# A change to a kernel

A Trainium2 kernel in raw Bass. Each change is traced through the code before it is run; then its result is given, and at the end why.

## The inputs

From the reference program:

~~~python
kernel_name = 'mk_dlrm_tower_d1_rec_r8_031a1e'
~~~

The reference program's inputs, by name, type and shape:

~~~text
dense_ctx: float32 [1024, 16]
ids: int32 [1024, 16]
tbl_0: float32 [1000, 256]
tbl_1: float32 [1250, 256]
tbl_2: float32 [1250, 256]
tbl_3: float32 [1000, 256]
tbl_4: float32 [1000, 256]
tbl_5: float32 [1000, 256]
tbl_6: float32 [1250, 256]
tbl_7: float32 [12500, 256]
tbl_8: float32 [1000, 256]
tbl_9: float32 [1250, 256]
tbl_10: float32 [12500, 256]
tbl_11: float32 [1250, 256]
tbl_12: float32 [12500, 256]
tbl_13: float32 [12500, 256]
tbl_14: float32 [12500, 256]
tbl_15: float32 [12500, 256]
W_top1: float32 [64, 512]
b_top1: float32 [512]
W_top2: float32 [512, 256]
b_top2: float32 [256]
W_top3: float32 [256, 1]
L0_rec_Ws: float32 [3, 16, 256]
L0_rec_bs: float32 [3, 16]
~~~

## The kernel

This version passes the check below.

~~~python
from contextlib import ExitStack
import concourse.bass as bass
from concourse import mybir
ALU = mybir.AluOpType
ACT = mybir.ActivationFunctionType
F32 = mybir.dt.float32
I32 = mybir.dt.int32
AX_X = mybir.AxisListType.X
P = 128
B = 1024
F = 16
E = 256
HALVES = E // P
FE = HALVES * P
TILES = B // P
STEPS = F // 2
LAYERS = 3
CTX = 16
H_IN = LAYERS * F + CTX
H1 = 512
H2 = 256
MAIN = [4 * j for j in range(STEPS)]
RING = sum(MAIN[:STEPS - 1])
SLOT = [sum(MAIN[:j]) if j < STEPS - 1 else MAIN[1] + MAIN[2] for j in range(STEPS)]
GROUP = 4
GROUP_SLOT = [SLOT[j] + GROUP * i for j in range(STEPS) for i in range(MAIN[j] // GROUP)]
ROUNDS = len(GROUP_SLOT) // 4
ROUND_STEP = [min(j for j in range(STEPS) if sum(MAIN[:j + 1]) >= 4 * GROUP * (r + 1)) for r in range(ROUNDS)]
DIAG_ROUND = ROUNDS - 2
ODD_ROUND = ROUNDS + 1
N_ROUND = ROUNDS + 2
BANKS = 5
BANK_OF_PRODUCTS = [(0, 0), (0, 1), (1, 0), (1, 1), (2, 0), (2, 1), (3, 1)]
BANK_ROUND = [1, 3, 6, 7, ODD_ROUND]
BANK_COLS = [GROUP * P] * 4 + [2 * P]
SUM_SLOTS = sum(BANK_COLS) // P
POOL_G_FIRST = [0] * STEPS
POOL_G = [0, 0, 1, 1, 2, 2, 3, 2]
POOL_G_LAST = [0, 1, 2, 3, 3, 4, 4, 4]
GATHERED_AT = [[], [], [0], [1, 2], [3], [4], [], [5, 6, 7]]
N_DVE = STEPS
N_POOL = sum(g > 0 for g in POOL_G)
XBANKS = 4
ACC_OF_BANK = [0, 1, 1, 0, 1]
ACC_OF_PT = 0
SETUP_STEPS = 10
SHARED = 6
def pool_features(t):
    if isinstance(t, int) and t in (0, TILES - 1):
        return POOL_G_LAST if t else POOL_G_FIRST
    return POOL_G
def pool_count(t, j):
    if isinstance(t, int) and t == 0:
        return 0
    return N_POOL * (t - 1) + sum(g > 0 for g in pool_features(t)[:j + 1])
def place(r):
    return r if r < DIAG_ROUND else r + 1
def rounds_of(slots):
    return [i // 4 for i, first in enumerate(GROUP_SLOT) if any(first <= s < first + GROUP for s in slots)]
def last_round(slots, before=ROUNDS):
    return place(max(r for r in rounds_of(slots) if r < before))
def build(nc, dense_ctx, ids, tables, W_top1, b_top1, W_top2, b_top2, W_top3, Ws, bs, out):
    with ExitStack() as ctx:
        def sb(name, shape, dt=F32):
            return ctx.enter_context(nc.sbuf_tensor(name, shape, dt))
        def ps(name, shape, dt=F32):
            return ctx.enter_context(nc.psum_tensor(name, shape, dt))
        def sem(name):
            return ctx.enter_context(nc.semaphore(name))
        idx = sb("idx", [P, 2, F], I32)
        rows = sb("rows", [P, F, E])
        xt = sb("xt", [P, 2, F, FE])
        prod = sb("prod", [P, RING, FE])
        diag = sb("diag", [P, F, FE])
        odd = sb("odd", [P, STEPS, FE])
        relu0 = sb("relu0", [P, SUM_SLOTS, P])
        pt = sb("pt", [P, GROUP * P])
        y = sb("y", [P, 2, F // 4, F // 2, 4 * F])
        h = sb("h", [P, 2, P])
        ident = sb("ident", [P, P])
        fold = sb("fold", [P, 2 * F])
        z0_part = sb("z0_part", [P, P])
        second = sb("second", [P, 1])
        w_rows = sb("w_rows", [LAYERS * F, E])
        w0 = sb("w0", [P, HALVES, 2, 2 * F])
        w0_half = sb("w0_half", [P, HALVES, 2 * F])
        w12 = sb("w12", [P, HALVES, 2 * F])
        bias_all = sb("bias_all", [P, LAYERS * F])
        bias_masked = sb("bias_masked", [P, F])
        bias0 = sb("bias0", [P, 1])
        bias0_2nd = sb("bias0_2nd", [P, 1])
        bias_bank = sb("bias_bank", [P, 3])
        vec_rows = sb("vec_rows", [8, P])
        vec = sb("vec", [P, 8])
        w1 = sb("w1", [H_IN, H1])
        w2 = sb("w2", [P, H1 // P, H2])
        h_t = sb("h_t", [H_IN, P])
        hid1 = sb("hid1", [P, H1 // P, P])
        hid2 = sb("hid2", [P, H2 // P, P])
        score = sb("score", [1, B])
        x_ps = [ps(f"x_ps{i}", [P, 2, FE]) for i in range(XBANKS)]
        acc = [ps(f"acc{i}", [P, GROUP * P]) for i in range(2)]
        p_ps = ps("p_ps", [P, F // 4, 2, F, 4])
        mlp = ps("mlp", [P, H1])
        late_banks = [bank[:, :, :].rearrange("p f e -> p (f e)") for bank in x_ps[1:4]]
        idx_loaded = [sem(f"idx_loaded{i}") for i in range(2)]
        ctx_loaded = [sem(f"ctx_loaded{i}") for i in range(2)]
        weights_loaded = sem("weights_loaded")
        rows_landed = [sem(f"rows_landed{j}") for j in range(STEPS)]
        zeroed = sem("zeroed")
        ident_ready = sem("ident_ready")
        setup_turned = sem("setup_turned")
        setup_copied = sem("setup_copied")
        setup_step = sem("setup_step")
        turned = sem("turned")
        copied = sem("copied")
        squared = sem("squared")
        dve_mult = sem("dve_mult")
        pool_mult = sem("pool_mult")
        odd_mult = sem("odd_mult")
        rounds_done = sem("rounds_done")
        projected = sem("projected")
        relued = sem("relued")
        pt_copied = sem("pt_copied")
        z0_summed = sem("z0_summed")
        z0_copied = sem("z0_copied")
        z0_folded = sem("z0_folded")
        z0_ready = sem("z0_ready")
        p_ready = sem("p_ready")
        y_ready = sem("y_ready")
        y_summed = sem("y_summed")
        y_shared = sem("y_shared")
        h_turned = sem("h_turned")
        h_copied = sem("h_copied")
        hid1_ready = sem("hid1_ready")
        hid1_relued = sem("hid1_relued")
        hid2_ready = sem("hid2_ready")
        hid2_relued = sem("hid2_relued")
        zero_ready = sem("zero_ready")
        score_ready = sem("score_ready")
        score_copied = sem("score_copied")
        out_written = sem("out_written")
        ids_t = ids.rearrange("(t p) f -> t p f", p=P)
        ctx_t = dense_ctx.rearrange("(t p) c -> t p c", p=P)
        def need(eng, semaphore, value):
            if not isinstance(value, int) or value > 0:
                eng.wait_ge(semaphore, value)
        def over_tiles(eng, tile):
            for t in range(3):
                tile(t, t % 2)
            with eng.Fori(0, (TILES - 4) // 2) as pair:
                tile(2 * pair + 3, 1)
                tile(2 * pair + 4, 0)
            tile(TILES - 1, (TILES - 1) % 2)
        def loads(t, parity):
            return 8 * (t - parity) + 16
        def scaled(t, layer, half, i):
            if is_last(t):
                return 4 * t + 3 * (layer - 1) + (3 if half else 2 if i >= F // 4 else 1)
            return 4 * t + 2 * (layer - 1) + half + 1
        def slots_of(j, features, others):
            return [SLOT[j] + 2 * j * f + g for f in features for g in others]
        def free_slots(eng, t, j, slots):
            if j == STEPS - 1:
                eng.wait_ge(rounds_done, N_ROUND * t + last_round(slots, before=ROUNDS - 2) + 1)
            elif not is_first(t):
                eng.wait_ge(rounds_done, N_ROUND * (t - 1) + last_round(slots) + 1)
        def is_first(t):
            return isinstance(t, int) and t == 0
        def is_last(t):
            return isinstance(t, int) and t == TILES - 1
        def exists(t):
            return not isinstance(t, int) or 0 <= t < TILES
        def mlp_bank(t):
            if isinstance(t, int) and t >= TILES - 3:
                return late_banks[t - (TILES - 3)]
            return mlp
        def tower(t, c):
            if is_last(t):
                return (late_banks[2], late_banks[0], acc[0], acc[1])[c][:, 0:P]
            return mlp_bank(t)[:, c * P:(c + 1) * P]
        def chunks(t, n, c):
            return n * t + (c + 1 if is_last(t) else n)
        block = ctx.enter_context(nc.Block())
        @block.sync
        def _(sp):
            sp.dma_start(idx[:, 0, :], ids_t[0]).then_inc(idx_loaded[0], 16)
            sp.dma_start(idx[:, 1, :], ids_t[1]).then_inc(idx_loaded[1], 16)
            sp.dma_start(w_rows[:, :], Ws.rearrange("l o e -> (l o) e")).then_inc(weights_loaded, 16)
            sp.dma_start(vec_rows[0:4, :], b_top1.rearrange("(c p) -> c p", p=P)).then_inc(weights_loaded, 16)
            sp.dma_start(vec_rows[4:6, :], b_top2.rearrange("(c p) -> c p", p=P)).then_inc(weights_loaded, 16)
            sp.dma_start(vec_rows[6:8, :], W_top3.rearrange("(c p) o -> c (p o)", p=P)).then_inc(weights_loaded, 16)
            sp.dma_start(bias_all[:, :], bs.rearrange("l o -> (l o)").partition_broadcast(P)).then_inc(weights_loaded, 16)
            sp.dma_start(w1[:, :], W_top1).then_inc(weights_loaded, 16)
            sp.dma_start(w2[:, :, :], W_top2.rearrange("(c p) n -> p c n", p=P)).then_inc(weights_loaded, 16)
            sp.dma_start(h[:, 0, LAYERS * F:H_IN], ctx_t[0]).then_inc(ctx_loaded[0], 16)
            sp.dma_start(h[:, 1, LAYERS * F:H_IN], ctx_t[1]).then_inc(ctx_loaded[1], 16)
            def load_idx(t, parity):
                sp.wait_ge(turned, STEPS * (t - 1))
                sp.dma_start(idx[:, parity, :], ids_t[t]).then_inc(idx_loaded[parity], 16)
            def load_ctx(t, parity):
                sp.wait_ge(h_turned, t - 1)
                sp.dma_start(h[:, parity, LAYERS * F:H_IN], ctx_t[t]).then_inc(ctx_loaded[parity], 16)
            load_idx(2, 0)
            load_idx(3, 1)
            with sp.Fori(0, TILES // 2 - 2) as pair:
                for parity in range(2):
                    load_idx(2 * pair + 4 + parity, parity)
                    load_ctx(2 * pair + 2 + parity, parity)
            load_ctx(TILES - 2, 0)
            load_ctx(TILES - 1, 1)
            sp.wait_ge(score_copied, TILES)
            sp.dma_start(out.rearrange("b o -> o b"), score[:, :]).then_inc(out_written, 16)
            sp.wait_ge(out_written, 16)
        @block.gpsimd
        def _(pool):
            pool.memset(ident[:, :], 0.0).then_inc(zeroed, 1)
            pool.wait_ge(zeroed, 1)
            pool.affine_select(out=ident[:, :], in_=ident[:, :], compare_op=ALU.not_equal, fill=1.0,
                               base=0, pattern=[[-1, P]], channel_multiplier=1).then_inc(ident_ready, 1)
            def gather(parity, j):
                for f in (2 * j, 2 * j + 1):
                    pool.indirect_dma_start(
                        out=rows[:, f, :], out_offset=None, in_=tables[f],
                        in_offset=bass.IndirectOffsetOnAxis(ap=idx[:, parity, f:f + 1], axis=0),
                    ).then_inc(rows_landed[j], 16)
            def multiply(t, parity, j):
                pool.wait_ge(copied, STEPS * t + j + 1)
                n = pool_features(t)[j]
                free_slots(pool, t, j, slots_of(j, (0, 1), range(n)))
                new_x = xt[:, parity, 2 * j:2 * j + 2, :]
                old_x = xt[:, parity, 0:n, :]
                out_ = prod[:, SLOT[j]:SLOT[j] + MAIN[j], :].rearrange("p (f g) e -> p f g e", f=2)[:, :, 0:n, :]
                if n == 1:
                    pool.tensor_tensor(out_[:, :, 0, :], old_x.to_broadcast([P, 2, FE]), new_x,
                                       ALU.mult).then_inc(pool_mult, 1)
                else:
                    pool.tensor_tensor(out_, old_x.unsqueeze(1).to_broadcast([P, 2, n, FE]),
                                       new_x.unsqueeze(2).to_broadcast([P, 2, n, FE]),
                                       ALU.mult).then_inc(pool_mult, 1)
            def multiply_odd(t, parity):
                pool.wait_ge(copied, STEPS * t + STEPS)
                need(pool, rounds_done, N_ROUND * t)
                by_pair = xt[:, parity, :, :].rearrange("p (j two) e -> p j two e", two=2)
                pool.tensor_tensor(odd[:, :, :], by_pair[:, :, 0, :], by_pair[:, :, 1, :],
                                   ALU.mult).then_inc(odd_mult, 1)
            def tile(t, parity):
                for j in range(STEPS):
                    if j == 2 and exists(t + 1):
                        pool.wait_ge(idx_loaded[1 - parity], loads(t + 1, 1 - parity))
                    if pool_features(t)[j]:
                        multiply(t, parity, j)
                    if j == STEPS - 1 and not is_first(t):
                        multiply_odd(t, parity)
                    if exists(t + 1):
                        for g in GATHERED_AT[j]:
                            if is_first(t):
                                pool.wait_ge(turned, g + 1)
                            gather(1 - parity, g)
                if is_first(t):
                    multiply_odd(t, parity)
            pool.wait_ge(idx_loaded[0], 16)
            for j in range(STEPS):
                gather(0, j)
            over_tiles(pool, tile)
        @block.scalar
        def _(act):
            act.wait_ge(setup_step, 2)
            act.wait_ge(setup_turned, 1)
            for half in range(HALVES):
                turned_w = mlp[:, half * 64:half * 64 + LAYERS * F]
                act.copy(w0[:, half, 0, 0:F], turned_w[:, 0:F])
                act.copy(w0[:, half, 1, F:2 * F], turned_w[:, 0:F])
                act.mul(w0_half[:, half, 0:F], turned_w[:, 0:F], 0.5)
                act.copy(w12[:, half, :], turned_w[:, F:3 * F])
            act.copy(vec[:, :], mlp[:, P:P + 8]).then_inc(setup_copied, 1)
            def features(t, parity, j):
                act.wait_ge(turned, STEPS * t + j + 1)
                if j == 0 and exists(t - 2):
                    act.wait_ge(projected, t - 1)
                    act.wait_ge(odd_mult, t - 1)
                act.copy(xt[:, parity, 2 * j:2 * j + 2, :], x_ps[j % XBANKS][:, :, :]).then_inc(copied, 1)
            def squares(t, parity, q):
                if q == 0:
                    need(act, rounds_done, N_ROUND * (t - 1) + DIAG_ROUND + 1 if exists(t - 1) else 0)
                act.wait_ge(copied, STEPS * t + 2 * q + 2)
                act.activation(diag[:, 4 * q:4 * q + 4, :], xt[:, parity, 4 * q:4 * q + 4, :],
                               ACT.Square).then_inc(squared, 1)
            def relu_bank(t, k):
                act.wait_ge(rounds_done, N_ROUND * t + BANK_ROUND[k] + 1)
                if k == 0 and exists(t - 1):
                    act.wait_ge(z0_summed, t)
                n = BANK_COLS[k] // P
                act.activation(relu0[:, GROUP * k:GROUP * k + n, :].rearrange("p n b -> p (n b)"),
                               acc[ACC_OF_BANK[k]][:, 0:BANK_COLS[k]], ACT.Relu,
                               bias=bias_bank[:, max(k - 2, 0):max(k - 2, 0) + 1], scale=2.0).then_inc(relued, 1)
            def copy_pt(t):
                act.wait_ge(projected, t + 1)
                need(act, p_ready, t)
                act.copy(pt[:, :], acc[ACC_OF_PT][:, :]).then_inc(pt_copied, 1)
            def copy_z0_part(t):
                act.wait_ge(z0_summed, t + 1)
                act.copy(z0_part[:, :], mlp[:, 0:P]).then_inc(z0_copied, 1)
            def copy_z0(t, parity):
                act.wait_ge(z0_folded, t + 1)
                act.wait_ge(ctx_loaded[parity], loads(t, parity))
                act.copy(h[:, parity, 0:F], mlp[:, 0:F]).then_inc(z0_ready, 1)
            def sum_layer(t, parity, layer, half, outputs=F // 2):
                for i in range(outputs):
                    if i == 0 or is_last(t) and half == 0 and i == F // 4:
                        act.wait_ge(y_ready, scaled(t, layer, half, i))
                    o = layer * F + half * (F // 2) + i
                    last = act.activation(y[:, half, :, i, :], y[:, half, :, i, :], ACT.Relu,
                                          bias=bias_all[:, o:o + 1], accum_out=h[:, parity, o:o + 1])
                last.then_inc(y_summed, 1)
            def copy_h(t):
                act.wait_ge(h_turned, t + 1)
                act.copy(h_t[:, :], tower(t, 0)[0:H_IN, :]).then_inc(h_copied, 1)
            def relu_hid1(t):
                for c in range(H1 // P):
                    act.wait_ge(hid1_ready, chunks(t, H1 // P, c))
                    act.activation(hid1[:, c, :], tower(t, c), ACT.Relu,
                                   bias=vec[:, c:c + 1]).then_inc(hid1_relued, 1)
            def relu_hid2(t):
                for c in range(H2 // P):
                    act.wait_ge(hid2_ready, chunks(t, H2 // P, c))
                    act.activation(hid2[:, c, :], tower(t, c), ACT.Relu,
                                   bias=vec[:, 4 + c:5 + c]).then_inc(hid2_relued, 1)
            def copy_score(t):
                act.wait_ge(score_ready, t + 1)
                act.copy(score[:, bass.ts(t, P)], tower(t, 2)[0:1, :]).then_inc(score_copied, 1)
            def tile(t, parity):
                one, two, three = exists(t - 1), exists(t - 2), exists(t - 3)
                other = 1 - parity
                features(t, parity, 3)
                features(t, parity, 4)
                if three:
                    copy_h(t - 3)
                if one:
                    relu_bank(t - 1, 2)
                if two:
                    sum_layer(t - 2, parity, 1, 1)
                features(t, parity, 5)
                if three:
                    relu_hid1(t - 3)
                if one:
                    relu_bank(t - 1, 3)
                features(t, parity, 6)
                if one:
                    relu_bank(t - 1, 4)
                features(t, parity, 7)
                if three:
                    relu_hid2(t - 3)
                squares(t, parity, 0)
                if three:
                    copy_score(t - 3)
                if two:
                    sum_layer(t - 2, parity, 2, 0)
                if exists(t + 1):
                    features(t + 1, other, 0)
                squares(t, parity, 1)
                if one:
                    copy_z0_part(t - 1)
                relu_bank(t, 0)
                if two:
                    sum_layer(t - 2, parity, 2, 1)
                if one:
                    copy_z0(t - 1, other)
                if exists(t + 1):
                    features(t + 1, other, 1)
                copy_pt(t)
                squares(t, parity, 2)
                if exists(t + 1):
                    features(t + 1, other, 2)
                relu_bank(t, 1)
                squares(t, parity, 3)
                if one:
                    sum_layer(t - 1, other, 1, 0)
            def finish(t, parity):
                other = 1 - parity
                relu_bank(t, 2)
                sum_layer(t - 1, other, 1, 1, F // 2 - SHARED)
                copy_h(t - 2)
                relu_bank(t, 3)
                relu_bank(t, 4)
                relu_hid1(t - 2)
                sum_layer(t - 1, other, 2, 0)
                sum_layer(t - 1, other, 2, 1, F // 2 - SHARED)
                relu_hid2(t - 2)
                copy_h(t - 1)
                sum_layer(t, parity, 1, 0)
                sum_layer(t, parity, 1, 1, F // 2 - SHARED)
                copy_score(t - 2)
                relu_hid1(t - 1)
                sum_layer(t, parity, 2, 0)
                relu_hid2(t - 1)
                sum_layer(t, parity, 2, 1, F // 2 - SHARED)
                copy_score(t - 1)
                copy_h(t)
                relu_hid1(t)
                relu_hid2(t)
                copy_score(t)
            for j in range(3):
                features(0, 0, j)
            act.wait_ge(setup_step, SETUP_STEPS)
            over_tiles(act, tile)
            finish(TILES - 1, (TILES - 1) % 2)
        @block.vector
        def _(dve):
            dve.memset(w0[:, :, :, :], 0.0).then_inc(setup_step, 1)
            dve.memset(w0_half[:, :, :], 0.0).then_inc(setup_step, 1)
            dve.memset(h[:, :, H_IN:P], 0.0)
            dve.memset(fold[:, F:2 * F], 0.0)
            steps = [2]
            def link(instruction):
                instruction.then_inc(setup_step, 1)
                steps[0] += 1
                dve.wait_ge(setup_step, steps[0])
            dve.wait_ge(ident_ready, 1)
            dve.wait_ge(weights_loaded, 16 * 7)
            link(dve.tensor_reduce(fold[:, 0:F], ident[:, :].rearrange("p (k o) -> p o k", o=F), AX_X, ALU.add))
            link(dve.tensor_reduce(second[:, :], ident[:, :].rearrange("p (k o) -> p k o", o=2 * F)[:, :, F:2 * F],
                                   mybir.AxisListType.XY, ALU.add))
            link(dve.tensor_tensor(bias_masked[:, :], fold[:, 0:F], bias_all[:, 0:F], ALU.mult))
            link(dve.tensor_reduce(bias0[:, :], bias_masked[:, :], AX_X, ALU.add))
            link(dve.tensor_tensor(bias0_2nd[:, :], bias0[:, :], second[:, :], ALU.mult))
            link(dve.tensor_scalar(bias_bank[:, 0:1], bias0[:, :], 2.0, None, ALU.mult))
            link(dve.tensor_tensor(bias_bank[:, 1:2], bias0[:, :], bias0_2nd[:, :], ALU.add))
            link(dve.scalar_tensor_tensor(out=bias_bank[:, 2:3], in0=bias0_2nd[:, :], scalar=-2.0,
                                          in1=bias_bank[:, 0:1], op0=ALU.mult, op1=ALU.add))
            assert steps[0] == SETUP_STEPS
            def multiply(t, parity, j, feature=None):
                dve.wait_ge(copied, STEPS * t + j + 1)
                g0, g1 = pool_features(t)[j], 2 * j
                free_slots(dve, t, j, slots_of(j, (0, 1) if feature is None else (feature,), range(g0, g1)))
                n = g1 - g0
                out_ = prod[:, SLOT[j]:SLOT[j] + MAIN[j], :].rearrange("p (f g) e -> p f g e", f=2)[:, :, g0:g1, :]
                if feature is None:
                    a = xt[:, parity, g0:g1, :].unsqueeze(1).to_broadcast([P, 2, n, FE])
                    b = x_ps[j % XBANKS][:, :, :].unsqueeze(2).to_broadcast([P, 2, n, FE])
                    dve.tensor_tensor(out_, a, b, ALU.mult).then_inc(dve_mult, 1)
                else:
                    b = x_ps[j % XBANKS][:, feature:feature + 1, :].to_broadcast([P, n, FE])
                    dve.tensor_tensor(out_[:, feature, :, :], xt[:, parity, g0:g1, :], b, ALU.mult).then_inc(dve_mult, 1)
            def copy_z0_part(t):
                dve.wait_ge(z0_summed, t + 1)
                dve.tensor_copy(z0_part[:, :], mlp[:, 0:P]).then_inc(z0_copied, 1)
            def copy_z0(t, parity):
                dve.wait_ge(z0_folded, t + 1)
                dve.wait_ge(ctx_loaded[parity], loads(t, parity))
                dve.tensor_copy(h[:, parity, 0:F], mlp[:, 0:F]).then_inc(z0_ready, 1)
            def scale_layer(t, parity, layer, half):
                if layer == 1 and half == 0:
                    dve.wait_ge(z0_ready, t + 1)
                    dve.wait_ge(p_ready, t + 1)
                if layer == 1:
                    need(dve, y_summed, 4 * t - 1 + half if exists(t - 1) else 0)
                    if half == 1 and is_last(t):
                        dve.wait_ge(y_shared, 2)
                if layer == 2 and half == 0:
                    dve.wait_ge(y_summed, 4 * t + 2)
                    if isinstance(t, int) and t >= TILES - 2:
                        dve.wait_ge(y_shared, 2 * (t - (TILES - 2)) + 1)
                n = F // 4 if is_last(t) and half == 0 else F // 2
                for i in range(0, F // 2, n):
                    o = half * (F // 2) + i
                    a = p_ps[:, :, layer - 1, o:o + n, :].rearrange("p c o i -> p c (o i)")
                    b = h[:, parity, (layer - 1) * F:layer * F]
                    dve.tensor_tensor(y[:, half, :, i:i + n, :].rearrange("p c o (i g) -> p c (o i) g", g=F),
                                      a.unsqueeze(3).to_broadcast([P, F // 4, n * 4, F]),
                                      b.unsqueeze(1).unsqueeze(1).to_broadcast([P, F // 4, n * 4, F]),
                                      ALU.mult).then_inc(y_ready, 1)
            def share_layer(t, parity, layer):
                dve.wait_ge(zero_ready, 1)
                dve.wait_ge(y_ready, scaled(t, layer, 1, F // 2))
                for i in range(F // 2 - SHARED, F // 2):
                    o = layer * F + F // 2 + i
                    last = dve.scalar_tensor_tensor(out=y[:, 1, :, i, :], in0=y[:, 1, :, i, :],
                                                    scalar=bias_all[:, o:o + 1],
                                                    in1=zero.unsqueeze(1).to_broadcast([P, F // 4, 4 * F]),
                                                    op0=ALU.add, op1=ALU.max, accum_out=h[:, parity, o:o + 1])
                last.then_inc(y_shared, 1)
            def tile(t, parity):
                one, two = exists(t - 1), exists(t - 2)
                other = 1 - parity
                if two:
                    scale_layer(t - 2, parity, 1, 1)
                multiply(t, parity, 1)
                multiply(t, parity, 2)
                multiply(t, parity, 3)
                if two:
                    scale_layer(t - 2, parity, 2, 0)
                multiply(t, parity, 4)
                if two:
                    scale_layer(t - 2, parity, 2, 1)
                multiply(t, parity, 5)
                multiply(t, parity, 6)
                if is_last(t):
                    multiply(t, parity, 7, 0)
                if one:
                    scale_layer(t - 1, other, 1, 0)
                if not is_last(t):
                    multiply(t, parity, 7, 0)
                multiply(t, parity, 7, 1)
            def finish(t, parity):
                other = 1 - parity
                dve.memset(zero, 0.0).then_inc(zero_ready, 1)
                scale_layer(t - 1, other, 1, 1)
                share_layer(t - 1, other, 1)
                scale_layer(t - 1, other, 2, 0)
                copy_z0_part(t)
                scale_layer(t - 1, other, 2, 1)
                copy_z0(t, parity)
                share_layer(t - 1, other, 2)
                scale_layer(t, parity, 1, 0)
                scale_layer(t, parity, 1, 1)
                share_layer(t, parity, 1)
                scale_layer(t, parity, 2, 0)
                scale_layer(t, parity, 2, 1)
                share_layer(t, parity, 2)
            zero = x_ps[0][:, 0, 0:1]
            over_tiles(dve, tile)
            finish(TILES - 1, (TILES - 1) % 2)
        @block.tensor
        def _(pe):
            pe.wait_ge(weights_loaded, 16 * 7)
            pe.wait_ge(ident_ready, 1)
            for half in range(HALVES):
                pe.transpose(mlp[:, half * 64:half * 64 + LAYERS * F], w_rows[:, half * P:(half + 1) * P],
                             ident[0:LAYERS * F, 0:LAYERS * F])
            pe.transpose(mlp[:, P:P + 8], vec_rows[:, :], ident[0:8, 0:8]).then_inc(setup_turned, 1)
            def turn(t, j):
                pe.wait_ge(rows_landed[j], 32 * t + 32)
                if j >= XBANKS or exists(t - 1):
                    before = t if j >= XBANKS else t - 1
                    jb = (j - XBANKS) % STEPS
                    pe.wait_ge(copied, STEPS * before + jb + 1)
                    if jb > 0:
                        pe.wait_ge(dve_mult, N_DVE * before + (jb if jb < STEPS - 1 else N_DVE))
                for f in range(2):
                    for half in range(HALVES):
                        last = pe.transpose(x_ps[j % XBANKS][:, f, half * P:(half + 1) * P],
                                            rows[:, 2 * j + f, half * P:(half + 1) * P], ident[:, :])
                last.then_inc(turned, 1)
            def bank_free(t, k):
                if k == 0:
                    need(pe, relued, BANKS * (t - 1) + 4 if exists(t - 1) else 0)
                elif k == 1:
                    need(pe, relued, BANKS * t)
                elif k == 2:
                    pe.wait_ge(relued, BANKS * t + 2)
                elif k == 3:
                    pe.wait_ge(pt_copied, t + 1)
                elif k == 4:
                    pe.wait_ge(relued, BANKS * t + 3)
            def contract(t, k, second_half, groups, weights, cols):
                for half in range(HALVES):
                    for c in range(4):
                        last = pe.matmul(acc[ACC_OF_BANK[k]][32 * c:32 * c + 32, 0:cols], weights[:, half, :],
                                         groups[c][:, :, half * P:(half + 1) * P],
                                         start=(not second_half and half == 0),
                                         stop=((second_half or k == BANKS - 1) and half == HALVES - 1),
                                         tile_position=(0, 32 * c))
                last.then_inc(rounds_done, 1)
            def product_round(t, r):
                j = ROUND_STEP[r]
                bank, second_half = BANK_OF_PRODUCTS[r]
                pe.wait_ge(dve_mult, N_DVE * t + (N_DVE if r == ROUNDS - 1 else j))
                need(pe, pool_mult, pool_count(t, j))
                if not second_half:
                    bank_free(t, bank)
                groups = [prod[:, GROUP_SLOT[4 * r + c]:GROUP_SLOT[4 * r + c] + GROUP, :] for c in range(4)]
                contract(t, bank, second_half, groups, w0[:, :, second_half, :], GROUP * P)
            def diag_round(t):
                pe.wait_ge(squared, 4 * t + 4)
                bank_free(t, 3)
                contract(t, 3, 0, [diag[:, 4 * c:4 * c + 4, :] for c in range(4)], w0_half, GROUP * P)
            def odd_round(t):
                pe.wait_ge(odd_mult, t + 1)
                bank_free(t, 4)
                contract(t, 4, 0, [odd[:, 2 * c:2 * c + 2, :] for c in range(4)], w0[:, :, 0, :], 2 * P)
            def project(t, parity):
                pe.wait_ge(copied, STEPS * t + STEPS)
                pe.wait_ge(relued, BANKS * t + 1)
                for half in range(HALVES):
                    for c in range(4):
                        last = pe.matmul(acc[ACC_OF_PT][32 * c:32 * c + 32, :], w12[:, half, :],
                                         xt[:, parity, 4 * c:4 * c + 4, half * P:(half + 1) * P],
                                         start=(half == 0), stop=(half == HALVES - 1), tile_position=(0, 32 * c))
                last.then_inc(projected, 1)
            def turn_pt(t):
                pe.wait_ge(pt_copied, t + 1)
                need(pe, y_ready, 4 * t)
                for i in range(4):
                    last = pe.transpose(p_ps[:, :, :, :, i].rearrange("p c l o -> p (c l o)"),
                                        pt[:, i * P:(i + 1) * P], ident[:, :])
                last.then_inc(p_ready, 1)
            def sum_z0(t):
                pe.wait_ge(relued, BANKS * (t + 1))
                if exists(t - 2):
                    pe.wait_ge(score_copied, t - 2 if is_last(t) else t - 1)
                for n in range(SUM_SLOTS):
                    c = n % 4
                    last = pe.matmul(mlp[32 * c:32 * c + 32, 0:P], fold[:, :], relu0[:, n, :],
                                     start=(n < 4), stop=(n >= SUM_SLOTS - 4), tile_position=(0, 32 * c))
                last.then_inc(z0_summed, 1)
            def fold_z0(t):
                pe.wait_ge(z0_copied, t + 1)
                pe.matmul(mlp[:, 0:F], z0_part[:, :], fold[:, 0:F], start=True, stop=True).then_inc(z0_folded, 1)
            def turn_h(t, parity, newest):
                pe.wait_ge(ctx_loaded[parity], loads(t, parity))
                pe.wait_ge(y_summed, 4 * t + 4)
                if isinstance(t, int) and t >= TILES - 2:
                    pe.wait_ge(y_shared, 2 * (t - (TILES - 2)) + 2)
                if mlp_bank(t) is mlp:
                    pe.wait_ge(z0_ready, newest + 1)
                pe.transpose(tower(t, 0), h[:, parity, :], ident[:, :]).then_inc(h_turned, 1)
            def top1(t):
                pe.wait_ge(h_copied, t + 1)
                for c in range(H1 // P):
                    pe.matmul(tower(t, c), w1[:, c * P:(c + 1) * P], h_t[:, :],
                              start=True, stop=True).then_inc(hid1_ready, 1)
            def top2(t):
                for m in range(H2 // P):
                    for c in range(H1 // P):
                        if m == 0:
                            pe.wait_ge(hid1_relued, chunks(t, H1 // P, c))
                        last = pe.matmul(tower(t, m), w2[:, c, m * P:(m + 1) * P], hid1[:, c, :],
                                         start=(c == 0), stop=(c == H1 // P - 1))
                    last.then_inc(hid2_ready, 1)
            def top3(t):
                for c in range(H2 // P):
                    pe.wait_ge(hid2_relued, chunks(t, H2 // P, c))
                    last = pe.matmul(tower(t, 2)[0:1, :], vec[:, 6 + c:7 + c], hid2[:, c, :],
                                     start=(c == 0), stop=(c == H2 // P - 1))
                last.then_inc(score_ready, 1)
            def tile(t, parity):
                one, two, three = exists(t - 1), exists(t - 2), exists(t - 3)
                turn(t, 3)
                turn(t, 4)
                if one:
                    product_round(t - 1, 6)
                turn(t, 5)
                if three:
                    top1(t - 3)
                turn(t, 6)
                if one:
                    odd_round(t - 1)
                if three:
                    top2(t - 3)
                turn(t, 7)
                product_round(t, 0)
                if three:
                    top3(t - 3)
                if exists(t + 1):
                    turn(t + 1, 0)
                if one:
                    sum_z0(t - 1)
                product_round(t, 1)
                if one:
                    turn_pt(t - 1)
                product_round(t, 2)
                if one:
                    fold_z0(t - 1)
                if exists(t + 1):
                    turn(t + 1, 1)
                project(t, parity)
                if exists(t + 1):
                    turn(t + 1, 2)
                product_round(t, 3)
                product_round(t, 4)
                if two and not is_last(t):
                    turn_h(t - 2, parity, t - 1)
                diag_round(t)
                if not is_last(t):
                    product_round(t, 5)
            def finish(t, parity):
                product_round(t, 5)
                product_round(t, 6)
                turn_h(t - 2, parity, t - 1)
                odd_round(t)
                top1(t - 2)
                sum_z0(t)
                top2(t - 2)
                fold_z0(t)
                turn_pt(t)
                top3(t - 2)
                turn_h(t - 1, 1 - parity, t)
                top1(t - 1)
                top2(t - 1)
                top3(t - 1)
                turn_h(t, parity, t)
                top1(t)
                top2(t)
                top3(t)
            for j in range(3):
                turn(0, j)
            pe.wait_ge(setup_copied, 1)
            pe.wait_ge(setup_step, SETUP_STEPS)
            over_tiles(pe, tile)
            finish(TILES - 1, (TILES - 1) % 2)
_TABLES = [f"tbl_{f}" for f in range(F)]
_INS = ["dense_ctx", "ids", *_TABLES, "W_top1", "b_top1", "W_top2", "b_top2", "W_top3", "L0_rec_Ws", "L0_rec_bs"]
def kernel(**inputs):
    import numpy as np
    import concourse.bacc as bacc
    from concourse.bass_utils import run_bass_kernel_spmd
    nc = bacc.Bacc("TRN2", target_bir_lowering=False, num_devices=1)
    arrays, args = {}, {}
    for name in _INS:
        a = np.ascontiguousarray(inputs[name])
        arrays[f"in_{name}"] = a
        args[name] = nc.dram_tensor(f"in_{name}", a.shape, mybir.dt.from_np(a.dtype), kind="ExternalInput").ap()
    out = nc.dram_tensor("out", (B, 1), F32, kind="ExternalOutput").ap()
    build(nc, args["dense_ctx"], args["ids"], [args[n] for n in _TABLES], args["W_top1"], args["b_top1"],
          args["W_top2"], args["b_top2"], args["W_top3"], args["L0_rec_Ws"], args["L0_rec_bs"], out)
    r = run_bass_kernel_spmd(nc, [arrays], core_ids=[0])
    return r.results[0]["out"]
~~~

## The check

Each version is built for the chip and then run in the instruction-level simulator with its race detector on. The run must end, and the outputs must be finite and agree with the reference within bounds. A version can fail by a data race, a semaphore race, a deadlock, NaN or inf, wrong values, a read of memory that it has not written, or a refusal by the build. The simulator fills memory that was never written with NaN and refuses most reads of bytes that still belong to an earlier tile.

## Change 1, to the kernel above

~~~diff
--- before.py
+++ after.py
@@ -45,6 +45,7 @@
 ACC_OF_PT = 0
 SETUP_STEPS = 10
 SHARED = 6
+ACT_G = 6
 def pool_features(t):
     if isinstance(t, int) and t in (0, TILES - 1):
         return POOL_G_LAST if t else POOL_G_FIRST
@@ -127,6 +128,7 @@
         z0_folded = sem("z0_folded")
         z0_ready = sem("z0_ready")
         p_ready = sem("p_ready")
+        y_begun = sem("y_begun")
         y_ready = sem("y_ready")
         y_summed = sem("y_summed")
         y_shared = sem("y_shared")
@@ -265,15 +267,16 @@
             over_tiles(pool, tile)
         @block.scalar
         def _(act):
-            act.wait_ge(setup_step, 2)
-            act.wait_ge(setup_turned, 1)
-            for half in range(HALVES):
-                turned_w = mlp[:, half * 64:half * 64 + LAYERS * F]
-                act.copy(w0[:, half, 0, 0:F], turned_w[:, 0:F])
-                act.copy(w0[:, half, 1, F:2 * F], turned_w[:, 0:F])
-                act.mul(w0_half[:, half, 0:F], turned_w[:, 0:F], 0.5)
-                act.copy(w12[:, half, :], turned_w[:, F:3 * F])
-            act.copy(vec[:, :], mlp[:, P:P + 8]).then_inc(setup_copied, 1)
+            def copy_weights():
+                act.wait_ge(setup_step, 2)
+                act.wait_ge(setup_turned, 1)
+                for half in range(HALVES):
+                    turned_w = mlp[:, half * 64:half * 64 + LAYERS * F]
+                    act.copy(w0[:, half, 0, 0:F], turned_w[:, 0:F])
+                    act.copy(w0[:, half, 1, F:2 * F], turned_w[:, 0:F])
+                    act.mul(w0_half[:, half, 0:F], turned_w[:, 0:F], 0.5)
+                    act.copy(w12[:, half, :], turned_w[:, F:3 * F])
+                act.copy(vec[:, :], mlp[:, P:P + 8]).then_inc(setup_copied, 1)
             def features(t, parity, j):
                 act.wait_ge(turned, STEPS * t + j + 1)
                 if j == 0 and exists(t - 2):
@@ -305,7 +308,23 @@
                 act.wait_ge(z0_folded, t + 1)
                 act.wait_ge(ctx_loaded[parity], loads(t, parity))
                 act.copy(h[:, parity, 0:F], mlp[:, 0:F]).then_inc(z0_ready, 1)
+            def begin_layer(t, parity, layer):
+                if layer == 1:
+                    act.wait_ge(z0_ready, t + 1)
+                    act.wait_ge(p_ready, t + 1)
+                else:
+                    act.wait_ge(y_summed, 4 * t + 2)
+                    if isinstance(t, int) and t >= TILES - 2:
+                        act.wait_ge(y_shared, 2 * (t - (TILES - 2)) + 1)
+                for g in range(ACT_G):
+                    z_g = h[:, parity, (layer - 1) * F + g:(layer - 1) * F + g + 1]
+                    for half in range(2):
+                        a = p_ps[:, :, layer - 1, half * (F // 2):(half + 1) * (F // 2), :].rearrange("p c o i -> p c (o i)")
+                        out_ = y[:, half, :, :, :].rearrange("p c o (i g) -> p c (o i) g", g=F)[:, :, :, g]
+                        last = act.mul(out_, a, z_g)
+                last.then_inc(y_begun, 1)
             def sum_layer(t, parity, layer, half, outputs=F // 2):
+                act.wait_ge(y_begun, 2 * t + layer)
                 for i in range(outputs):
                     if i == 0 or is_last(t) and half == 0 and i == F // 4:
                         act.wait_ge(y_ready, scaled(t, layer, half, i))
@@ -340,6 +359,7 @@
                     relu_bank(t - 1, 2)
                 if two:
                     sum_layer(t - 2, parity, 1, 1)
+                    begin_layer(t - 2, parity, 2)
                 features(t, parity, 5)
                 if three:
                     relu_hid1(t - 3)
@@ -369,6 +389,8 @@
                 if exists(t + 1):
                     features(t + 1, other, 1)
                 copy_pt(t)
+                if one:
+                    begin_layer(t - 1, other, 1)
                 squares(t, parity, 2)
                 if exists(t + 1):
                     features(t + 1, other, 2)
@@ -383,13 +405,16 @@
                 copy_h(t - 2)
                 relu_bank(t, 3)
                 relu_bank(t, 4)
+                begin_layer(t - 1, other, 2)
                 relu_hid1(t - 2)
                 sum_layer(t - 1, other, 2, 0)
                 sum_layer(t - 1, other, 2, 1, F // 2 - SHARED)
                 relu_hid2(t - 2)
                 copy_h(t - 1)
+                begin_layer(t, parity, 1)
                 sum_layer(t, parity, 1, 0)
                 sum_layer(t, parity, 1, 1, F // 2 - SHARED)
+                begin_layer(t, parity, 2)
                 copy_score(t - 2)
                 relu_hid1(t - 1)
                 sum_layer(t, parity, 2, 0)
@@ -402,6 +427,7 @@
                 copy_score(t)
             for j in range(3):
                 features(0, 0, j)
+            copy_weights()
             act.wait_ge(setup_step, SETUP_STEPS)
             over_tiles(act, tile)
             finish(TILES - 1, (TILES - 1) % 2)
@@ -465,13 +491,14 @@
                 for i in range(0, F // 2, n):
                     o = half * (F // 2) + i
                     a = p_ps[:, :, layer - 1, o:o + n, :].rearrange("p c o i -> p c (o i)")
-                    b = h[:, parity, (layer - 1) * F:layer * F]
-                    dve.tensor_tensor(y[:, half, :, i:i + n, :].rearrange("p c o (i g) -> p c (o i) g", g=F),
-                                      a.unsqueeze(3).to_broadcast([P, F // 4, n * 4, F]),
-                                      b.unsqueeze(1).unsqueeze(1).to_broadcast([P, F // 4, n * 4, F]),
+                    b = h[:, parity, (layer - 1) * F + ACT_G:layer * F]
+                    out_ = y[:, half, :, i:i + n, :].rearrange("p c o (i g) -> p c (o i) g", g=F)[:, :, :, ACT_G:F]
+                    dve.tensor_tensor(out_, a.unsqueeze(3).to_broadcast([P, F // 4, n * 4, F - ACT_G]),
+                                      b.unsqueeze(1).unsqueeze(1).to_broadcast([P, F // 4, n * 4, F - ACT_G]),
                                       ALU.mult).then_inc(y_ready, 1)
             def share_layer(t, parity, layer):
                 dve.wait_ge(zero_ready, 1)
+                dve.wait_ge(y_begun, 2 * t + layer)
                 dve.wait_ge(y_ready, scaled(t, layer, 1, F // 2))
                 for i in range(F // 2 - SHARED, F // 2):
                     o = layer * F + F // 2 + i
@@ -523,12 +550,12 @@
             finish(TILES - 1, (TILES - 1) % 2)
         @block.tensor
         def _(pe):
-            pe.wait_ge(weights_loaded, 16 * 7)
-            pe.wait_ge(ident_ready, 1)
-            for half in range(HALVES):
-                pe.transpose(mlp[:, half * 64:half * 64 + LAYERS * F], w_rows[:, half * P:(half + 1) * P],
-                             ident[0:LAYERS * F, 0:LAYERS * F])
-            pe.transpose(mlp[:, P:P + 8], vec_rows[:, :], ident[0:8, 0:8]).then_inc(setup_turned, 1)
+            def turn_weights():
+                pe.wait_ge(weights_loaded, 16 * 7)
+                for half in range(HALVES):
+                    pe.transpose(mlp[:, half * 64:half * 64 + LAYERS * F], w_rows[:, half * P:(half + 1) * P],
+                                 ident[0:LAYERS * F, 0:LAYERS * F])
+                pe.transpose(mlp[:, P:P + 8], vec_rows[:, :], ident[0:8, 0:8]).then_inc(setup_turned, 1)
             def turn(t, j):
                 pe.wait_ge(rows_landed[j], 32 * t + 32)
                 if j >= XBANKS or exists(t - 1):
@@ -565,6 +592,9 @@
             def product_round(t, r):
                 j = ROUND_STEP[r]
                 bank, second_half = BANK_OF_PRODUCTS[r]
+                if is_first(t) and r == 0:
+                    pe.wait_ge(setup_copied, 1)
+                    pe.wait_ge(setup_step, SETUP_STEPS)
                 pe.wait_ge(dve_mult, N_DVE * t + (N_DVE if r == ROUNDS - 1 else j))
                 need(pe, pool_mult, pool_count(t, j))
                 if not second_half:
@@ -591,6 +621,7 @@
             def turn_pt(t):
                 pe.wait_ge(pt_copied, t + 1)
                 need(pe, y_ready, 4 * t)
+                need(pe, y_begun, 2 * t)
                 for i in range(4):
                     last = pe.transpose(p_ps[:, :, :, :, i].rearrange("p c l o -> p (c l o)"),
                                         pt[:, i * P:(i + 1) * P], ident[:, :])
@@ -693,10 +724,10 @@
                 top1(t)
                 top2(t)
                 top3(t)
+            pe.wait_ge(ident_ready, 1)
             for j in range(3):
                 turn(0, j)
-            pe.wait_ge(setup_copied, 1)
-            pe.wait_ge(setup_step, SETUP_STEPS)
+            turn_weights()
             over_tiles(pe, tile)
             finish(TILES - 1, (TILES - 1) % 2)
 _TABLES = [f"tbl_{f}" for f in range(F)]
~~~

### Trace

1. The hunks in order.
- `ACT_G = 6` and the semaphore `y_begun` are new.
- The ScalarE weight copies become `copy_weights()` (`mlp`, `w0`, `w0_half`, `w12`, `vec`, `setup_copied`).
- `begin_layer` on ScalarE reads `p_ps` and one column of `h`, writes `y` columns g = 0..5 of both halves, and increments `y_begun`. `sum_layer` waits on `y_begun`.
- Calls to `begin_layer` are added in `tile` and `finish`; `copy_weights()` is called after three `features`.
- VectorE `scale_layer` writes only g = 6..15; `share_layer` waits on `y_begun`.
- TensorE gets `turn_weights()`, the setup waits move into `product_round(0, 0)`, and `turn_pt` waits on `y_begun >= 2*t`.

2. Setup order. TensorE waits on `ident_ready`, runs `turn(0, 0..2)`, then `turn_weights`. ScalarE runs `features(0, 0, 0..2)`, which needs `turned` 1..3, then `copy_weights`, which needs `setup_turned`. No cycle arises. The first read of `w0` is in `product_round(0, 0)`, now behind `setup_copied` and `setup_step >= 10`. `project`, `diag_round` and `top3` come later on the same queue. The next write of `mlp` is `sum_z0(0)`, also after that wait. Setup closes.

3. Legality. `act.mul(out_, a, z_g)` has a PSUM fp32 input of shape [128, 4, 32], an SBUF output of the same shape with element step 16, and a [128, 1] scale. The merge `(o i)` is contiguous in `p_ps`. The Trainium skill, "ScalarE: Activation LUTs", allows the scale to be a per-partition pointer. The body of `act.mul` is not printed, so no refusal follows from the printed lines. No space is added.

4. Counts of `y_begun`. ScalarE calls layer 1 of tile 0 in `tile(1)`, layer 2 of tile 0 in `tile(2)`, layer 1 of tile 1 later in `tile(2)`. The values are 1, 2, 3, which match `2*t + layer`. The tail gives (5,2) = 12 and (6,1) = 13 in `tile(7)`, then 14, 15, 16 in `finish`. `turn_pt(1)` in TensorE `tile(2)` needs 2, given early in ScalarE `tile(2)` after `sum_layer(0, ·, 1, 1)`. That call needs `y_ready >= 2`, the first VectorE operation of `tile(2)`. The counts agree.

5. Does `begin_layer(t-1, other, 1)` block? For t = 1 it needs `z0_ready >= 1`, from `copy_z0(0)` earlier on ScalarE, and `p_ready >= 1`, from `turn_pt(0)`, which TensorE issues before `fold_z0(0)`. In `finish`, `begin_layer(7, ·, 1)` needs `turn_pt(7)`, which needs `y_begun >= 14` from the earlier `begin_layer(6, ·, 2)`. That call needs `y_shared >= 1`, from `share_layer(6, ·, 1)`, which needs `y_begun >= 13`. No deadlock shows in these trips.

6. The PSUM bank. `p_ps` is [128, 4, 2, 16, 4] fp32: 512 elements, 2048 bytes, exactly one bank, on all 128 partitions. Before the change only VectorE read it. Can ScalarE and VectorE now read it together?
- ScalarE, `tile(1)`: `begin_layer(0, 0, 1)` waits on `z0_ready >= 1` and `p_ready >= 1`, then issues 12 reads of `p_ps`.
- VectorE, `tile(1)`: `scale_layer(0, 0, 1, 0)` waits on `z0_ready >= 1` and `p_ready >= 1`; its `y_summed` wait is 0 since `exists(-1)` is false. It then reads `p_ps[:, :, 0, 0:8, :]`.
- `scale_layer` has no wait on `y_begun`, and `begin_layer` has no wait on `y_ready`.
- Indirect order, VectorE side: the preceding `multiply(1, ·, 6)` waits on `copied >= 15`, from `features(1, ·, 6)`, far before `begin_layer` on ScalarE. Its `free_slots` wait is at most `rounds_done >= 9`, tile 0's rounds.
- Indirect order, ScalarE side: `begin_layer` follows `copy_pt(1)`, which waits on `projected >= 2`. TensorE reaches `project(1)` after `product_round(1, 2)` and `turn(2, 1)`. With `MAIN` prefix sums 0, 4, 12, 24, 40, 60, `ROUND_STEP[2] = 5`, so `dve_mult >= 8 + 5`. `turn(2, 1)` has `jb = 5`, the same 13. Both stop at `multiply(1, ·, 5)`, before `scale_layer`.

Neither read is ordered with the other. The Trainium skill, "PSUM — Partial Sum Buffer", states that two engines on one bank and quadrant collide, a ScalarE read against a VectorE read included, whatever the columns. This is an unordered pair on one bank.

7. Timing of that pair. VectorE reaches `scale_layer` after one `multiply` past count 13 and after `z0_ready`; ScalarE reaches `begin_layer` after `copy_z0`, `features(2, ·, 1)` and `copy_pt(1)`. The two fall close together. The pair repeats for layer 2: in `tile(2)`, `begin_layer(0, ·, 2)` and `scale_layer(0, ·, 2, 0)` both start on `y_summed >= 2` alone. It recurs on every tile through `finish`.

8. Write after read on `y`, layer 1. `begin_layer(t-1, ·, 1)` writes both halves of `y` and has no wait on `y_summed`. The last users of those bytes are ScalarE's own `sum_layer(t-2, ·, 2, 0)` and `sum_layer(t-2, ·, 2, 1)`, earlier in the same `tile`, which read and write `y` in place. For t = 2, is `y_summed >= 4` known to ScalarE? Its waits are `z0_ready >= 2`, from its own later `copy_z0(1)`, and `p_ready >= 2`. `copy_z0` was issued after `sum_layer(0, ·, 2, 1)` on a strict FIFO queue and increments on completion. If completion on ScalarE follows issue order, that wait covers the sums; the Trainium skill does not say so for ScalarE. This stays possible only.

9. The same in `finish`. `begin_layer(7, ·, 1)` overwrites `y[:, 1]` columns that VectorE's `share_layer(6, ·, 2)` reads and writes for i = 2..7. VectorE's own write guards this with `dve.wait_ge(y_shared, 2)`. ScalarE waits on `z0_ready >= 8`, from `copy_z0(7)`, which VectorE issues before `share_layer(6, ·, 2)`. Just before, `copy_h(6)` waits on `h_turned >= 7`, and `turn_h(6)` waits on `y_shared >= 2`. That chain orders it.

10. Layer 2 and values. `begin_layer(t, ·, 2)` waits on `y_summed >= 4*t + 2`, which covers both layer 1 sums and their `accum_out` into `h[16:32]`; tiles 6 and 7 add `y_shared` 1 and 3. ScalarE writes g = 0..5 and VectorE g = 6..15, so every byte of `y` is written before `sum_layer`, which waits on both semaphores. The two write sets are disjoint but interleaved, 24 bytes against 40 in each 64. `turn_pt` overwrites `p_ps` only after `y_ready >= 4*t` and `y_begun >= 2*t`, so that write is closed.

11. Weighing. Setup, counts, coverage and the TensorE write of `p_ps` close. The same-engine case of step 8 is possible and comes later. The pair of step 6 is unordered on every schedule and is met first, in `tile(1)`, between `act.mul` in `begin_layer(0, 0, 1)` and `dve.tensor_tensor` in `scale_layer(0, 0, 1, 0)`. A pass needs the detector to ignore two reads of one bank. The forecast is a PSUM bank conflict on `p_ps`, reported as a data race.

Verdict before the run: it fails with a data race (chance of passing: 14 in 100).

### Result

The version failed with a data race.

~~~text
PsumBankConflict: PSUM bank conflict (core 0): Activation READ(p_ps) and the earlier DVE READ(p_ps) both use PSUM bank 6, partitions 0-31, and nothing orders them: the earlier instruction is DVE instruction #30 and engine Activation is only synchronized with DVE instructions through #25.
Prior Instruction I-1591 : DVE TensorTensor out=[dt.float32@y_set+2054:[[4096, 128], [16, 128], [1, 10]]] in=[dt.float32@p_ps_set+32:[[512, 128], [128, 4], [1, 32], [0, 10]], dt.float32@h_set+6:[[256, 128], [0, 4], [0, 32], [1, 10]]] op=AluOpType.mult  update:S[y_ready]++1
Current Instruction I-705 : ACT Activation wait:S[p_ready]>=1 out=[dt.float32@y_set:[[4096, 128], [16, 128]]] in=[dt.float32@p_ps_set:[[512, 128], [128, 4], [1, 32]], 0, dt.float32@h_set:[[256, 128], [1, 1]], 0] func=ActivationFunctionType.Identity 
~~~

## Trying a fix

Step 6 found it: I-1591 is VectorE's `scale_layer(0, 0, 1, 0)`, I-705 ScalarE's first `act.mul` in `begin_layer`, both reading `p_ps` in bank 6; ScalarE knows VectorE only through #25, not #30. Step 7's layer-2 pair needs the same order: VectorE must wait on `y_begun`.

~~~diff
--- before.py
+++ after.py
@@ -488,4 +488,6 @@
                     if isinstance(t, int) and t >= TILES - 2:
                         dve.wait_ge(y_shared, 2 * (t - (TILES - 2)) + 1)
+                if half == 0:
+                    dve.wait_ge(y_begun, 2 * t + layer)
                 n = F // 4 if is_last(t) and half == 0 else F // 2
                 for i in range(0, F // 2, n):
~~~

Each `begin_layer` now completes before VectorE reads that layer. In the other direction, `sum_layer` of half 1 waits on `y_ready` before ScalarE's next `begin_layer`, so the accesses alternate. The new risk is a deadlock, but `begin_layer` needs nothing behind the new wait: `copy_pt` needs multiplies only through step 5, and the `finish` chain also unwinds. A hidden fault in the reordered setup or same-engine writes of `y` remains possible, yet a pass is much likelier. Chance of passing: 88 in 100.

The patched version passed the check.

The run confirms the wait: with `y_begun` counted before half 0 of each layer, the check passes (not run on a chip). The patch cures the fault; VectorE can no longer start a layer while ScalarE scales its own columns. The cause's "`scale_layer(0, 0, 1, 0)`" is false: I-1591 reads `p_ps_set+32` and writes `y_set+2054`, which is half 1, `scale_layer(0, 0, 1, 1)`. It follows half 0 on VectorE, so the same wait covers it.

## Why change 1 failed

The deciding rule comes from the message and from the Trainium skill, "PSUM — Partial Sum Buffer", which agree: accesses of two engines to one bank and quadrant must be ordered with each other, read against read and disjoint columns included. Before the change VectorE was the only reader of `p_ps`; its `p_ready` wait and the `y_ready` wait in `turn_pt` kept it apart from TensorE's write. On a chip an overlap raises `PSUM_COLLISION` and corrupts reads (not run).

The trace in hindsight. Step 6 decided it: one bank, two readers, no wait between them. One count in step 1 is wrong: each `act.mul` reads one column of `h`, so a call of `begin_layer` reads six (`ACT_G`), not one. Steps 6 and 11 named the half 0 read in VectorE `tile(1)` as partner; the message names the half 1 read, first in VectorE `tile(2)` and equally unordered. Step 3 rested on the unprinted `act.mul`; the message shows it built as an Identity activation with a pointer operand. Step 8's doubt, `begin_layer` layer 1 writing `y` with no `y_summed` wait, stands in the patched version too, so the checker accepts it; on the chip it is not run.

To carry over. When a change splits work on a PSUM tensor between ScalarE and VectorE, check that their accesses to one bank and quadrant, reads included, are ordered with each other; a shared wait on the producer's semaphore orders neither against the other.
